# A change to a kernel

A Trainium2 kernel in raw Bass. Each change is traced through the code before it is run; then its result is given, and at the end why.

## The inputs

From the reference program:

~~~python
kernel_name = 'mk_gnn_preln_d1_gnn_r32_3dbe6e'
~~~

The reference program's inputs, by name, type and shape:

~~~text
x: float32 [625, 768]
src: int32 [20000]
dst: int32 [20000]
L0_gnn_W1s: float32 [768, 768]
L0_gnn_b1s: float32 [768]
L0_gnn_W1d: float32 [768, 768]
L0_gnn_b1d: float32 [768]
L0_gnn_attn1: float32 [8, 96]
L0_gnn_ln1_w: float32 [768]
L0_gnn_ln1_b: float32 [768]
L0_gnn_Wos: float32 [768, 768]
L0_gnn_bos: float32 [768]
L0_gnn_Wod: float32 [768, 768]
L0_gnn_bod: float32 [768]
L0_gnn_attno: float32 [1, 768]
L0_gnn_lno_w: float32 [768]
L0_gnn_lno_b: float32 [768]
~~~

## The kernel

This version passes the check below. Parts that the changes do not touch are left out, as marked.

~~~python
import concourse.bass as bass
from concourse import mybir
from contextlib import ExitStack
def gnn_kernel(nc, x, src, dst, W1s, b1s, W1d, b1d, attn1, ln1_w, ln1_b,
               Wos, bos, Wod, bod, attno, lno_w, lno_b, out):
    f32, bf16, i32 = mybir.dt.float32, mybir.dt.bfloat16, mybir.dt.int32
    ALU, ACT, AX = mybir.AluOpType, mybir.ActivationFunctionType, mybir.AxisListType
    ds = bass.ds
    P = 128
    N, D = x.shape
    E = src.shape[0]
    NC = -(-N // P)
    NLAST = N - (NC - 1) * P
    KC = D // P
    H1 = attn1.shape[0]
    G = 4
    QT = -(-((E + (G - 1) * N) // G) // P)
    ROW = D + 8
    HALF = ROW // 2
    EP = 125
    ET = E // EP
    assert EP * ET == E and N <= NC * P and QT * P * G >= E
    LO = 32
    HI = NC * P // LO
    NEG = -1.0e30
    EPS = 1e-5
    RING = 3
    LOOPS = QT // RING
    SIX = 2 * RING
    ITEMS = QT + NC - 1
    src_sorted = nc.dram_tensor("src_sorted", [E + ET, 1], i32).ap()
    src_win = nc.dram_tensor("src_win", [E + 1, G], i32).ap()
    fs_table = [nc.dram_tensor(f"fs_table{l}", [NC * P, ROW], f32).ap() for l in range(2)]
    fd_table = [nc.dram_tensor(f"fd_table{l}", [NC * P, ROW], f32).ap() for l in range(2)]
    h_saved = nc.dram_tensor("h_saved", [P, NC * D], f32).ap()
    ctx = ExitStack()
    with ctx:
        def sb(name, shape, dt=f32):
            return ctx.enter_context(nc.sbuf_tensor(name, shape, dt))
        def sem(name):
            return ctx.enter_context(nc.semaphore(name))
# ... lines 42 to 50 left out
        dstq = sb("dstq", [P, QT])
        ident = sb("ident", [P, P])
# ... lines 53 to 64 left out
        dstT = sb("dstT", [QT, P])
        mnow = sb("mnow", [P, H1])
        ps = ctx.enter_context(nc.psum_tensor("ps", [P, 8, 512], f32))
        psf = ps[:, :, :].rearrange("p b n -> p (b n)")
        vflat = vres[:, :, :].rearrange("p t n -> p (t n)")
        gflat = gring[:, :, :, :].rearrange("p r g n -> p (r g n)")
# ... lines 71 to 73 left out
            def __init__(self, flat):
                self.flat, self.at = flat, 0
# ... lines 76 to 115 left out
        win4 = cv([ET, G], i32)
        ch = Carve(lnwb)
        dst_e = ch([ET], i32)
        dst_n = ch([ET], i32)
# ... lines 120 to 123 left out
        nodecnt = ch([1])
        cx = Carve(xt.rearrange("p a b -> p (a b)"))
        joint = cx([NC, P])
        base = cx([NC, P])
# ... lines 128 to 130 left out
        src_c = ch([1], i32)
        cf = Carve(fflat)
        ohA = cf([2 * NC, P])
        ohB = cf([2 * NC, QT])
        cz = Carve(zflat)
        wB = cz([NC, 3, QT])
        wB2 = cz([NC, QT])
# ... lines 138 to 147 left out
        imp = cx([4, QT])
        ctot = cx([4, QT])
        crun = cx([4, QT])
        q = cx([4, QT])
        qidx = cz([QT])
        e0 = cx([QT])
        left = cx([QT])
        e0i = gmax[:, :, :].rearrange("p t h -> p (t h)")[:, 0:QT].bitcast(i32)
        iota4 = cz([G])
        zeroQ = cz([QT])
        iota_lo = cz([P])
        def combine_views(H):
            cg = Carve(gflat[:, G * ROW:])
            v = {}
            v["brk"] = cg([H * P + 1])
            v["mT"] = cg([H, P])
            v["fwd"] = cg([H, P])
            assert cg.at <= G * ROW
            v["seg"] = cg([H, P])
            v["outer"] = cg([2, P])
            v["edge"] = cg([4, H])
            v["val"] = cg([QT, 2])
            v["dqe"] = cg([QT, 2])
            v["link"] = cg([2 * QT + 1])
            v["sf"] = cg([QT, 2])
            v["sm"] = cg([QT, 2])
            v["back"] = cg([2, H])
            v["w"] = cg([QT, H])
            v["iota"] = cg([P])
            v["hot"] = cg([RING, P])
            v["zrow"] = cg([512], bf16)
            return v
        wts = gflat[:, 0:2 * KC * D].rearrange("p (m k n) -> p m k n", m=2, k=KC)
        edges_in = sem("edges_in")
        x_in = [sem(f"x_in{k}") for k in range(3)]
        pad_ready = sem("pad_ready")
        params_in = [sem(f"params_in{l}") for l in range(2)]
        attn_in = sem("attn_in")
        ln_in = sem("ln_in")
        weights_in = [[sem(f"weights_in{l}_{m}") for m in range(2)] for l in range(2)]
        consts_ready = sem("consts_ready")
        pool_step = sem("pool_step")
        dve_step = sem("dve_step")
# ... lines 191 to 197 left out
        base_in = sem("base_in")
        base_mm = sem("base_mm")
        joint_ready = sem("joint_ready")
        joint_mm = sem("joint_mm")
        pos_ready = sem("pos_ready")
        scattered = sem("scattered")
        turn_done = sem("turn_done")
        order_known = sem("order_known")
        win_in = sem("win_in")
        win4_ready = sem("win4_ready")
        win_stored = sem("win_stored")
        e0_ready = sem("e0_ready")
        srcq_in = sem("srcq_in")
        var_ready = sem("var_ready")
        sd_ready = sem("sd_ready")
        h_ready = [sem(f"h_ready{l}") for l in range(2)]
        norm_ready = sem("norm_ready")
        h_stored = sem("h_stored")
        hT_mm = sem("hT_mm")
        hT_ready = sem("hT_ready")
        proj_mm = sem("proj_mm")
        proj_read = sem("proj_read")
        tbl_ready = sem("tbl_ready")
        tbl_stored = [sem(f"tbl_stored{k}") for k in range(4)]
        prep_done = sem("prep_done")
        idx_ready = [sem(f"idx_ready{l}") for l in range(2)]
        rows_in_a = [[sem(f"rows_in_a{l}_{r}") for r in range(RING)] for l in range(2)]
# ... lines 225 to 230 left out
        prod_ready = [sem(f"prod_ready{l}") for l in range(2)]
        sum_mm = [sem(f"sum_mm{l}") for l in range(2)]
        sum_saved = [sem(f"sum_saved{l}") for l in range(2)]
        seg_in = sem("seg_in")
        seg_mm = sem("seg_mm")
        z_ready = sem("z_ready")
        folded = sem("folded")
        loop_step = [sem(f"loop_step{l}") for l in range(2)]
        gmax_saved = [sem(f"gmax_saved{l}") for l in range(2)]
        w_arg = sem("w_arg")
        w_mm = sem("w_mm")
        w_ready = sem("w_ready")
        wT_ready = sem("wT_ready")
        comb_const = sem("comb_const")
# ... lines 245 to 253 left out
        ACT_EDGES = (G - 1, G)
        PER = (12, 10)
        LATE = (3, 2)
        FOLD = 6
        params = ((W1s, b1s, W1d, b1d, attn1, ln1_w, ln1_b), (Wos, bos, Wod, bod, attno, lno_w, lno_b))
        class Link:
            def __init__(self, eng, s):
                self.eng, self.s, self.n = eng, s, 0
            def __call__(self, ins):
                self.need(self.note(ins))
            def note(self, ins):
                self.n += 1
                ins.then_inc(self.s, 1)
                return self.n
            def need(self, count):
                self.eng.wait_ge(self.s, count)
        def bc(ap, axis, n):
            v = ap.unsqueeze(axis)
            shape = list(v.shape)
            shape[axis] = n
            return v.to_broadcast(shape)
        def stored_target(l, k):
            per_layer = len([n for n in range(2 * NC) if n % 4 == k])
            return 16 * per_layer * (l + 1)
        def kept(c):
            return fflat[:, c * D:(c + 1) * D] if c < RING else zflat[:, (c - RING) * D:(c - RING + 1) * D]
        def gmx(l):
            return gmax[:, :, :] if l == 0 else gmax[:, :, :].rearrange("p t h -> p (t h)")[:, 0:QT].unsqueeze(2)
# ... lines 282 to 292 left out
            def load_biases(l):
                for to, of in ((bias[:, 0, :], params[l][1]), (bias[:, 1, :], params[l][3])):
                    sp.dma_start(to, of.partition_broadcast(P)).then_inc(params_in[l], 16)
            def load_attention(l):
                sp.dma_start(a08[:, :], params[l][4].rearrange("h d -> (h d)").partition_broadcast(P))\
                    .then_inc(attn_in, 16)
            def load_weights(l, which=(0, 1)):
                for m in which:
                    sp.dma_start(wts[:, m, :, :], params[l][2 * m].rearrange("(k p) n -> p k n", p=P))\
                        .then_inc(weights_in[l][m], 16)
# ... lines 303 to 357 left out
        def _(po):
            step = Link(po, pool_step)
            def take_wait(k=0):
                return nc.gpsimd.tensor_tensor(turn[:, k + 1:k + 2], turn[:, 0:1], turn[:, 0:1], ALU.add)
# ... lines 362 to 385 left out
            with po.If(not_sorted > 0):
                with po.Fori(0, ET) as i:
                    po.wait_ge(pos_ready, i + 1)
                    take_wait().then_inc(turn_done, 1)
                    po.indirect_dma_start(src_sorted, bass.IndirectOffsetOnAxis(ap=pos_i[0:EP, :], axis=0),
                                          src_c[0:EP, :], None).then_inc(scattered, 16)
                    po.wait_ge(turn_done, i + 1)
                po.wait_ge(scattered, 16 * ET)
# ... lines 394 to 411 left out
                def sources(t):
                    for j in range(G):
                        po.indirect_dma_start(gring[:, t, j, :], None, fs_table[l],
                                              bass.IndirectOffsetOnAxis(ap=slotidx[:, t, j:j + 1], axis=0))\
                            .then_inc((rows_in_a, rows_in_b)[j // 2][l][t], 16)
                def destinations(t):
                    po.indirect_dma_start(fring[:, t, :], None, fd_table[l],
                                          bass.IndirectOffsetOnAxis(ap=slotidx[:, t, G:G + 1], axis=0))\
                        .then_inc(rows_in_a[l][t], 16)
# ... lines 421 to 430 left out
            def gathers(l, t, u, trip):
# ... lines 432 to 435 left out
                po.wait_ge(idx_ready[l], t * 2 + 2)
                po.wait_ge(sum_mm[l], (t - RING) * G + 2)
                take_wait()
                po.indirect_dma_start(fring[:, u, :], None, fd_table[l],
                                      bass.IndirectOffsetOnAxis(ap=slotidx[:, u, G:G + 1], axis=0))\
                    .then_inc(rows_in_a[l][u], 16)
                for j in range(G):
                    if j == 2:
                        po.wait_ge(sum_mm[l], (t - RING + 1) * G)
                        take_wait(1)
                    po.indirect_dma_start(gring[:, u, j, :], None, fs_table[l],
                                          bass.IndirectOffsetOnAxis(ap=slotidx[:, u, j:j + 1], axis=0))\
                        .then_inc((rows_in_a, rows_in_b)[j // 2][l][u], 16)
            def linear(l, t, u, trip):
                H = heads[l]
                po.wait_ge(rows_in_a[l][u], (trip + 1) * 48)
                po.wait_ge(rows_in_b[l][u], (trip + 1) * 32)
                nc.gpsimd.tensor_tensor(lin[:, u, :, 0:H], gring[:, u, :, D:D + H],
                                        bc(fring[:, u, D:D + H], 1, G), ALU.add).then_inc(lin_step[l], 1)
                po.wait_ge(lin_step[l], t + 1)
                po.wait_ge(prep_done, 1)
                mk = mask[:, ds(t, 1), :].rearrange("p a g -> p (a g)")
                nc.gpsimd.tensor_tensor(lin[:, u, :, 0:H], lin[:, u, :, 0:H],
                                        bc(mk, 2, H), ALU.add).then_inc(lin_ready[l], 1)
            def weigh3(t, u):
                po.wait_ge(exp_done[0], t + 1)
                row = gring[:, u, G - 1, 0:D].rearrange("p (h d) -> p h d", h=H1)
                nc.gpsimd.tensor_tensor(row, row, bc(gring[:, u, G - 1, D:D + H1], 2, D // H1), ALU.mult)\
                    .then_inc(prod3_ready, 1)
            for l in range(2):
# ... lines 466 to 485 left out
                cb = combine_views(heads[l])
                po.wait_ge(sum_mm[l], (QT - 1) * G)
                nc.gpsimd.memset(cb["zrow"][0:1, :], 0.0).then_inc(comb_const, 1)
                nc.gpsimd.iota(cb["iota"], pattern=[[1, P]], base=0, channel_multiplier=0,
# ... lines 490 to 495 left out
        def _(act):
            step = Link(act, act_step)
            def sqrt_var(n, of):
                act.wait_ge(var_ready, n)
                nc.scalar.activation(of, of, ACT.Sqrt).then_inc(sd_ready, 1)
            def copy_hT(l, c):
                act.wait_ge(hT_mm, NC * l + c + 1)
                b = 2 * (c % 2)
                nc.scalar.activation(hT[:, :, c * P:(c + 1) * P],
                                     psf[:, b * 512:b * 512 + D].rearrange("p (k n) -> p k n", k=KC),
                                     ACT.Copy).then_inc(hT_ready, 1)
            def weigh(l, t, u):
                H = heads[l]
# ... lines 509 to 524 left out
            def save(l, t, u):
                act.wait_ge(sum_mm[l], (t + 1) * G)
                b = 2 * u
                row = vres[:, ds(t, 1), :].rearrange("p a n -> p (a n)")
                nc.scalar.activation(row[:, 0:HALF], ps[:, b, 0:HALF], ACT.Copy)
                nc.scalar.activation(row[:, HALF:ROW], ps[:, b + 1, 0:HALF], ACT.Copy).then_inc(sum_saved[l], 1)
            def h_of(c):
                act.wait_ge(norm_ready, c + 1)
                nc.scalar.activation(ht[:, c, :], xt[:, c, :], ACT.Relu, bias=shift[:, c:c + 1],
                                     scale=rstd[:, c:c + 1]).then_inc(h_ready[0], 1)
# ... lines 535 to 544 left out
            for l in range(2):
# ... lines 546 to 559 left out
                cb = combine_views(heads[l])
                act.wait_ge(w_arg, l + 1)
                nc.scalar.activation(cb["mT"][0:QT, :, :], cb["mT"][0:QT, :, :], ACT.Exp).then_inc(wT_ready, 1)
                for c in range(NC):
                    act.wait_ge(mean_ready, NC * l + c + 1)
# ... lines 565 to 573 left out
        def _(ve):
            step = Link(ve, dve_step)
            tt, ts = nc.vector.tensor_tensor, nc.vector.tensor_scalar
            def pick(to, of, less):
                part = picked[:, :]
                step(nc.vector.memset(to[:, :], 0.0))
                for c in range(NC):
                    step(ts(part, chunkof[:, c:c + QT], float(c), None, ALU.is_equal))
                    if less:
                        step(nc.vector.scalar_tensor_tensor(part, of, -less * c, part, ALU.add, ALU.mult))
                    else:
                        step(tt(part, of, part, ALU.mult))
                    step(tt(to[:, c:c + QT], to[:, c:c + QT], part, ALU.add))
            def var_of(c):
                for k in range(2):
                    got = step.note(nc.vector.bn_stats(stats[:, c, 6 * k:6 * k + 6],
                                                       xt[:, c, k * (D // 2):(k + 1) * (D // 2)]))
                return got
            def deviation(c):
                ve.wait_ge(x_in[0 if c == 0 else 2 if c == NC - 1 else 1], 16)
                step.need(var_of(c))
                step(nc.vector.bn_aggr(mv[:, c, :], stats[:, c, :]))
                ts(rstd[:, c:c + 1], mv[:, c, 1:2], EPS, None, ALU.add).then_inc(var_ready, 1)
            def normalizer(c):
                ve.wait_ge(sd_ready, c + 1)
                step(nc.vector.reciprocal(rstd[:, c:c + 1], rstd[:, c:c + 1]))
                nc.vector.scalar_tensor_tensor(shift[:, c:c + 1], mv[:, c, 0:1], -1.0, rstd[:, c:c + 1],
                                               ALU.mult, ALU.mult).then_inc(norm_ready, 1)
            nc.vector.memset(xt[96:P, NC - 1, :], 0.0).then_inc(pad_ready, 1)
            step(nc.vector.memset(zero8, 0.0))
            def table_consts(l):
                ve.wait_ge(attn_in, 16 * (l + 1))
                step(ts(a02, a08[:, :], 0.2, None, ALU.mult))
                step(ts(a08[:, :], a08[:, :], 0.8, None, ALU.mult))
                for k in range(4):
                    step(nc.vector.memset(tbl[:, k, D:ROW], 1.0))
            def table(l, n):
                H = heads[l]
# ... lines 612 to 668 left out
            with ve.If(not_sorted > 0):
                for c in range(NC):
                    ts(rank[:, c, :], ident[:, :], first[:, 0, c:c + 1], None, ALU.mult).then_inc(base_in, 1)
                ve.wait_ge(base_mm, 1)
                nc.vector.tensor_copy(base.rearrange("p a b -> p (a b)"), psf[:, 0:NC * P])\
                    .then_inc(base_in, 1)
                with ve.Fori(0, ET) as i:
# ... lines 676 to 678 left out
                    tt(jd, oh_lo[0:EP, ds(i, 1), :].to_broadcast([EP, HI, LO]),
                       bc(oh_hi[0:EP, ds(i, 1), :].rearrange("p a c -> p (a c)"), 2, LO), ALU.mult).then_inc(joint_ready, 1)
                    ve.wait_ge(joint_mm, i + 1)
                    flat = lambda v: v[0:EP, :, :].rearrange("p a b -> p (a b)")
                    tt(flat(rank), psf[0:EP, 0:NC * P], flat(base), ALU.add).then_inc(base_in, 1)
                    ve.wait_ge(base_in, NC + 2 + i * 7)
                    tt(flat(rank), flat(rank), flat(joint), ALU.mult).then_inc(base_in, 1)
                    ve.wait_ge(base_in, NC + 3 + i * 7)
                    nc.vector.reduce_sum(pos_f[0:EP, :], flat(rank), axis=AX.X).then_inc(base_in, 1)
# ... lines 688 to 692 left out
                    tt(base.rearrange("p a b -> p (a b)"), base.rearrange("p a b -> p (a b)"),
                       psf[:, 1024:1024 + NC * P], ALU.add).then_inc(base_in, 1)
                    ve.wait_ge(base_in, NC + 7 + i * 7)
                    nc.vector.memset(rank[:, 0, 0:1], 0.0).then_inc(base_in, 1)
# ... lines 697 to 700 left out
            step(nc.vector.tensor_copy(posi, posn.rearrange("p a b -> p (a b)")))
            step(ts(posj, posi, P - 1, None, ALU.bitwise_and))
            step(nc.vector.tensor_copy(pdig[:, 0, :], posj))
            step(ts(posi, posi, P.bit_length() - 1, None, ALU.logical_shift_right))
            step(nc.vector.tensor_copy(pdig[:, 1, :], posi))
            step(tt(ohA, bc(iota_lo, 1, 2 * NC), bc(pdig[:, 0, :], 2, P), ALU.is_equal))
            step(tt(ohB, bc(iota_lo[:, 0:QT], 1, 2 * NC), bc(pdig[:, 1, :], 2, QT), ALU.is_equal))
            step(nc.vector.tensor_copy(wB[:, :, 0, :], ohB[:, 0:NC, :]))
            step(tt(wB[:, :, 1, :], ohB[:, 0:NC, :], bc(cnt[:, 0, :], 2, QT), ALU.mult))
            step(tt(wB[:, :, 2, :], ohB[:, 0:NC, :], bc(cnt[:, 1, :], 2, QT), ALU.mult))
            tt(wB2, ohB[:, NC:2 * NC, :], bc(cnt[:, 0, :], 2, QT), ALU.mult).then_inc(prep_in, 1)
            ve.wait_ge(win_in, 32)
            for j in range(G):
# ... lines 714 to 720 left out
            for k in range(4):
                step(nc.vector.tensor_tensor_scan(crun[:, k, :], ctot[:, k, :], zeroQ, 0.0, ALU.add, ALU.add))
            step(tt(crun, crun, ctot, ALU.subtract))
            step(tt(q.rearrange("p a b -> p (a b)"), crun.rearrange("p a b -> p (a b)"), ps[:, 3, 0:4 * QT], ALU.add))
            step(nc.vector.tensor_copy(dstq[:, :], q[:, 0, :]))
            step(ts(dstrow[:, :], q[:, 0, :], float(N - 1), None, ALU.min))
            step(tt(e0, qidx, q[:, 2, :], ALU.subtract))
            step(ts(e0, e0, float(G), None, ALU.mult))
            step(tt(e0, e0, q[:, 1, :], ALU.add))
            step(tt(left, q[:, 3, :], e0, ALU.subtract))
            ts(e0i, e0, float(E), None, ALU.min).then_inc(e0_ready, 1)
            table(0, 1)
            step(tt(mask[:, :, :], bc(iota4, 1, QT), bc(left, 2, G), ALU.is_ge))
            step(ts(mask[:, :, :], mask[:, :, :], NEG, None, ALU.mult))
            step(ts(posi[:, 0:NC], run[:, 1, :], float(QT * P - 1), None, ALU.min))
            step(ts(posi[:, 0:NC], posi[:, 0:NC], P.bit_length() - 1, None, ALU.logical_shift_right))
            step(nc.vector.tensor_copy(pdig[:, 0, 0:NC], posi[:, 0:NC]))
            step(tt(pdig[:, 0, 0:NC], pdig[:, 0, 0:NC], iota_lo[:, 0:NC], ALU.add))
            step(ts(chunkof[:, :], iota_lo[:, 0:ITEMS], pdig[:, 0, 1:2], None, ALU.is_ge))
            for c in range(2, NC):
                step(nc.vector.scalar_tensor_tensor(chunkof[:, :], iota_lo[:, 0:ITEMS], pdig[:, 0, c:c + 1],
                                                    chunkof[:, :], ALU.is_ge, ALU.add))
            step(nc.vector.tensor_copy(items[0:1, 0:ITEMS, 1], chunkof[0:1, :]))
            step(tt(items[0:1, 0:ITEMS, 0], iota_lo[0:1, 0:ITEMS], chunkof[0:1, :], ALU.subtract))
            pick(rel, dstq[:, :], float(P))
            nc.vector.memset(redu[:, :, :], 0.0).then_inc(prep_done, 1)
            def logits(l, t, u, trip, first=False):
                H = heads[l]
                per = PER[l]
                base = t * per - (0 if first else LATE[l])
                k = [0]
                def mark(ins):
                    k[0] += 1
                    ins.then_inc(loop_step[l], 1)
                    return k[0]
                def need(count):
                    ve.wait_ge(loop_step[l], base + count)
                def add(j):
                    return mark(tt(z[:, j % 2, :], gring[:, u, j, 0:D], fring[:, u, 0:D], ALU.add))
                def weigh(j):
                    kw = dict(accum_out=redu[:, j, 0:1]) if l else {}
                    ins = nc.vector.scalar_tensor_tensor(z[:, j % 2, :], z[:, j % 2, :], 0.0, a08[:, :],
                                                         ALU.max, ALU.mult, **kw)
                    if l or j % 2 == 0:
                        return mark(ins)
                    ins.then_inc(z_ready, 1)
                def folded_total(j):
                    return mark(add_folded(j))
                def total(j):
                    return mark(nc.vector.tensor_reduce(redu[:, j, :], z[:, j % 2, :].rearrange("p (h d) -> p h d", h=H),
                                                        axis=AX.X, op=ALU.add))
                ago = not first
                tl, ul = t - 1, (u - 1) % RING
                def logit():
                    ve.wait_ge(lin_ready[l], tl + 1)
                    return mark(tt(lgt[:, :, 0:H], redu[:, :, 0:H], lin[:, ul, :, 0:H], ALU.add))
                def largest():
                    return mark(nc.vector.tensor_reduce(mnow[:, 0:H], lgt[:, :, 0:H].rearrange("p g h -> p h g"),
                                                        axis=AX.X, op=ALU.max))
                ve.wait_ge(rows_in_a[l][u], (trip + 1) * 48)
                if l == 0:
# ... lines 782 to 815 left out
                else:
# ... lines 817 to 840 left out
                    weigh(2)
                assert k[0] == per - (LATE[l] if first else 0)
            def add_folded(j):
                return nc.vector.tensor_reduce(redu[:, j, :], ps[:, 6 + j // 2, 0:D // FOLD].rearrange("p (h n) -> p h n", h=H1),
                                               axis=AX.X, op=ALU.add)
            def finish(l, t, u):
                H = heads[l]
                tt(dlt[:, u, :, 0:H], lgt[:, :, 0:H], bc(mnow[:, 0:H], 1, G), ALU.subtract).then_inc(dlt_ready[l], 1)
                nc.vector.tensor_copy(gmx(l)[:, ds(t, 1), :].rearrange("p a h -> p (a h)"), mnow[:, 0:H])\
                    .then_inc(gmax_saved[l], 1)
            def segments(l):
                H = heads[l]
                cb = combine_views(H)
                T = QT
                dq = dstT[0:T, :]
                brk = cb["brk"]
                b3 = brk[0:T, 0:H * P].rearrange("p (h n) -> p h n", h=H)
                ve.wait_ge(seg_mm, 4 * l + 1)
                step(nc.vector.tensor_copy(dq, ps[0:T, 2, 0:P]))
                ve.wait_ge(sum_mm[l], (QT - 2) * G)
                step(nc.vector.memset(brk[0:T, :], 1.0))
                step(tt(b3[:, :, 1:P], bc(dq[:, 1:P], 1, H), bc(dq[:, 0:P - 1], 1, H), ALU.not_equal))
                step(ts(brk[0:T, :], brk[0:T, :], NEG, None, ALU.mult))
                ve.wait_ge(seg_mm, 4 * l + 2)
                step(nc.vector.tensor_copy(cb["mT"][0:T, :, :].rearrange("p h n -> p (h n)"), psf[0:T, 3072:3072 + H * P]))
                fl = lambda v: v[0:T, :, :].rearrange("p h n -> p (h n)")
                step(nc.vector.tensor_tensor_scan(fl(cb["fwd"]), brk[0:T, 0:H * P], fl(cb["mT"]), NEG, ALU.add, ALU.max))
                ve.wait_ge(sum_mm[l], (QT - 1) * G)
                step(nc.vector.tensor_tensor_scan(fl(cb["seg"])[:, ::-1], brk[0:T, 1:H * P + 1][:, ::-1],
                                                  fl(cb["fwd"])[:, ::-1], NEG, ALU.add, ALU.max))
                for k, at in ((0, 0), (1, P - 1)):
                    step(ts(cb["outer"][0:T, k, :], dq, dq[:, at:at + 1], NEG, ALU.not_equal, ALU.mult))
                    step(nc.vector.tensor_copy(cb["edge"][0:T, k, :], cb["seg"][0:T, :, at]))
                    last = nc.vector.tensor_copy(cb["edge"][0:T, 2 + k, :], dq[:, at:at + 1].to_broadcast([T, H]))
                    if k == 0:
                        step(last)
                last.then_inc(seg_in, 1)
                ve.wait_ge(seg_mm, 4 * l + 3)
                for k in range(2):
                    step(nc.vector.tensor_copy(cb["val"][0:H, :, k], ps[0:H, 5, k * T:(k + 1) * T]))
                    step(nc.vector.tensor_copy(cb["dqe"][0:H, :, k], ps[0:H, 5, (2 + k) * T:(3 + k) * T]))
                fe = lambda v: v[0:H, :, :].rearrange("p t k -> p (t k)")
                link = cb["link"]
                step(nc.vector.memset(link[0:H, :], 1.0))
                step(tt(link[0:H, 1:2 * T], fe(cb["dqe"])[:, 1:2 * T], fe(cb["dqe"])[:, 0:2 * T - 1], ALU.not_equal))
                step(ts(link[0:H, :], link[0:H, :], NEG, None, ALU.mult))
                step(nc.vector.tensor_tensor_scan(fe(cb["sf"]), link[0:H, 0:2 * T], fe(cb["val"]), NEG, ALU.add, ALU.max))
                nc.vector.tensor_tensor_scan(fe(cb["sm"])[:, ::-1], link[0:H, 1:2 * T + 1][:, ::-1],
                                             fe(cb["sf"])[:, ::-1], NEG, ALU.add, ALU.max).then_inc(seg_in, 1)
                ve.wait_ge(seg_mm, 4 * l + 4)
                step(nc.vector.tensor_copy(cb["back"][0:T, :, :].rearrange("p k h -> p (k h)"), ps[0:T, 5, 0:2 * H]))
                for k in range(2):
                    step(tt(cb["fwd"][0:T, :, :], bc(cb["outer"][0:T, k, :], 1, H), bc(cb["back"][0:T, k, :], 2, P), ALU.add))
                    step(tt(cb["seg"][0:T, :, :], cb["seg"][0:T, :, :], cb["fwd"][0:T, :, :], ALU.max))
                tt(cb["mT"][0:T, :, :], cb["mT"][0:T, :, :], cb["seg"][0:T, :, :], ALU.subtract).then_inc(w_arg, 1)
                ve.wait_ge(w_mm, l + 1)
                nc.vector.tensor_copy(cb["w"].rearrange("p t h -> p h t"),
                                      ps[:, 5, P:P + H * T].rearrange("p (h t) -> p h t", h=H)).then_inc(w_ready, 1)
                ve.wait_ge(w_ready, l + 1)
                if l:
                    pick(wsel, cb["w"].rearrange("p t h -> p (t h)"), 0.0)
            def hot(l, i, u, first, scale_tile):
                H = heads[l]
                cb = combine_views(H)
                if scale_tile and l == 0:
                    row = vres[:, ds(i, 1), :].rearrange("p a n -> p (a n)")
                    wt = cb["w"][:, ds(i, 1), :].rearrange("p a h -> p (a h)")
                    fe = row[:, 0:D].rearrange("p (h d) -> p h d", h=H)
                    ve.wait_ge(w_ready, l + 1)
                    tt(fe, fe, bc(wt, 2, D // H), ALU.mult)
                    tt(row[:, D:ROW], row[:, D:ROW], wt, ALU.mult)
                if not first:
                    ve.wait_ge(item_mm[l], i - (RING - 1))
                ve.wait_ge(comb_const, 2 * l + 2)
                if l == 0:
                    last = ts(cb["hot"][:, u, :], cb["iota"], rel[:, ds(i, 1)], None, ALU.is_equal)
                else:
                    last = ts(cb["hot"][:, u, :], cb["iota"], rel[:, ds(i, 1)], wsel[:, ds(i, 1)],
                              ALU.is_equal, ALU.mult)
                last.then_inc(hot_ready[l], 1)
            def nodes(l):
                H = heads[l]
                ve.wait_ge(item_mm[l], ITEMS)
                dcol = psf[:, NC * D:NC * D + NC * 8].rearrange("p (c h) -> p c h", h=8)[:, :, 0:H]
                dn = den[:, :, 0:H]
                step(ts(dn, dcol, 1e-30, None, ALU.max))
                step(nc.vector.reciprocal(dn, dn))
                for c in range(NC):
                    pc = psf[:, c * D:(c + 1) * D].rearrange("p (h d) -> p h d", h=H)
                    tt(xt[:, c, :].rearrange("p (h d) -> p h d", h=H), pc, bc(dn[:, c, :], 2, D // H), ALU.mult)\
                        .then_inc(mean_ready, 1)
                ve.wait_ge(kept_in, (32, 32 + 16 * (1 + NC - RING))[l])
                for c in range(NC + 1):
                    b = c - 1
                    if c < NC:
                        v = xt[:, c, :]
                        ve.wait_ge(mean_ready, NC * l + c + 1)
                        ve.wait_ge(elu_exp, NC * l + c + 1)
                        now = step.note(nc.vector.scalar_tensor_tensor(v, v, 0.0, expneg[:, c, :], ALU.max, ALU.add))
                    if c:
                        w = xt[:, b, :]
                        ve.wait_ge(sd_ready, NC * (l + 1) + b + 1)
                        ago = step.note(nc.vector.reciprocal(rstd[:, b:c], rstd[:, b:c]))
                    if c < NC:
                        step.need(now)
# ... lines 946 to 969 left out
                    if c < NC:
                        step.need(now)
                        ts(rstd[:, c:c + 1], mv[:, c, 1:2], EPS, None, ALU.add).then_inc(var_ready, 1)
                    if l == 0 and c >= NC - 2 and c < NC:
                        if c == NC - 2:
                            table_consts(1)
                        table(1, c - (NC - 2))
            for l in range(2):
# ... lines 978 to 994 left out
                nc.vector.tensor_reduce(mnow[:, 0:H], lgt[:, :, 0:H].rearrange("p g h -> p h g"),
                                        axis=AX.X, op=ALU.max).then_inc(loop_step[l], 1)
                ve.wait_ge(loop_step[l], n + 2)
                finish(l, QT - 1, u)
# ... lines 999 to 1008 left out
        def _(te):
            mm = nc.tensor.matmul
            def transposes(l, c):
                te.wait_ge(h_ready[l], c + 1)
                if c >= 2:
                    te.wait_ge(hT_ready, NC * l + c - 1)
                for k in range(KC):
                    b = 2 * (c % 2) * 512 + k * P
                    last = nc.tensor.transpose(psf[:, b:b + P], ht[:, c, k * P:(k + 1) * P], ident[:, :])
                last.then_inc(hT_mm, 1)
            def project(l, n):
                c, m = n // 2, n % 2
                te.wait_ge(weights_in[l][m], 16)
                te.wait_ge(hT_ready, NC * l + c + 1)
                if n >= 2:
                    te.wait_ge(proj_read, 2 * NC * l + n - 1)
                b = 4 + 2 * (n % 2)
                for hf in range(2):
                    for k in range(KC):
                        last = mm(ps[:, b + hf, 0:D // 2], hT[:, k, c * P:(c + 1) * P],
                                  wts[:, m, k, hf * (D // 2):(hf + 1) * (D // 2)],
                                  start=(k == 0), stop=(k == KC - 1))
                last.then_inc(proj_mm, 1)
# ... lines 1032 to 1051 left out
            with te.If(not_sorted > 0):
                te.wait_ge(base_in, NC)
                for c in range(NC):
                    last = mm(psf[:, c * P:(c + 1) * P], ones, rank[:, c, :], start=True, stop=True)
                last.then_inc(base_mm, 1)
                with te.Fori(0, ET) as i:
                    te.wait_ge(joint_ready, i + 1)
                    te.wait_ge(base_in, NC + 1)
                    fj = joint[0:EP, :, :].rearrange("p a b -> p (a b)")
                    for lhs, at, m in ((tri_strict[0:EP, 0:EP], 0, EP), (ones[0:EP, :], 1024, P)):
                        mm(psf[0:m, at:at + 512], lhs, fj[:, 0:512], start=True, stop=True)
                        last = mm(psf[0:m, at + 512:at + NC * P], lhs, fj[:, 512:NC * P], start=True, stop=True)
                    last.then_inc(joint_mm, 1)
            with te.Else():
# ... lines 1066 to 1068 left out
            for c in range(NC):
                mm(ps[:, 0, 0:3 * QT], ohA[:, c, :], wB[:, c, :, :].rearrange("p a b -> p (a b)"),
                   start=(c == 0), stop=(c == NC - 1))
            for c in range(NC):
                last = mm(ps[:, 1, 0:QT], ohA[:, NC + c, :], wB2[:, c, :], start=(c == 0), stop=(c == NC - 1))
            last.then_inc(prep_mm, 1)
            te.wait_ge(prep_in, 4)
            fi = imp.rearrange("p a b -> p (a b)")
            mm(ps[:, 2, 0:4 * QT], ones, fi, start=True, stop=True)
            mm(ps[:, 3, 0:4 * QT], tri_incl, fi, start=True, stop=True).then_inc(prep_mm, 1)
            project(0, 2)
            te.wait_ge(e0_ready, 1)
            transposes(0, 2)
            def fold(t, half):
                te.wait_ge(z_ready, t * 2 + (1 + half))
                parts = z[:, 1, :].rearrange("p (h f n) -> p f h n", h=H1, f=FOLD)
                to = ps[:, 6 + half, 0:D // FOLD].rearrange("p (h n) -> p h n", h=H1)
                for f in range(FOLD):
                    last = mm(to, ident[:, :], parts[:, f, :, :], start=(f == 0), stop=(f == FOLD - 1))
                last.then_inc(folded, 1)
            def add_edge(l, t, u, j, first=False):
                if j == 0 and not first:
                    te.wait_ge(sum_saved[l], t - (RING - 1))
                if j < ACT_EDGES[l]:
                    te.wait_ge(prod_ready[l], t * ACT_EDGES[l] + (j + 1))
                else:
                    te.wait_ge(prod3_ready, t + 1)
                for hf in range(2):
                    last = mm(ps[:, 2 * u + hf, 0:HALF], ident[:, :], gring[:, u, j, hf * HALF:(hf + 1) * HALF],
                              start=(j == 0), stop=(j == G - 1), skip_group_check=True)
                last.then_inc(sum_mm[l], 1)
            def sums(l, t, u, first=False):
                if l == 0:
                    fold(t + 1, 0)
                if not (first and u == 0):
                    add_edge(l, t - 1, (u - 1) % RING, G - 1)
                add_edge(l, t, u, 0, first)
                if l == 0:
                    fold(t + 1, 1)
                add_edge(l, t, u, 1)
                add_edge(l, t, u, 2)
            def item_trip(l, i0, n):
                why = "the items are made on the chip within these bounds"
                _, where = nc.values_load_multi_w_load_instructions(
                    items[0:1, ds(i0, n), :].rearrange("p i k -> p (i k)"), engines=(mybir.EngineType.PE,),
                    min_val=0, max_val=QT - 1, skip_runtime_bounds_check_because=why)
                for u in range(n):
                    C = nc.s_assert_within(where[2 * u + 1], 0, NC - 1, skip_runtime_bounds_check_because=why)
                    item(l, i0 + u, u % RING, where[2 * u], C)
            def item(l, i, u, T, C):
                cb = combine_views(heads[l])
                te.wait_ge(hot_ready[l], i + 1)
                te.wait_ge(comb_const, 2 * l + 2)
                row = vres[:, ds(T, 1), :].rearrange("p a n -> p (a n)")
                third = D // 3
                for k in range(3):
                    mm(psf[:, ds(C * D + k * third, third)], cb["hot"][:, u, :], row[:, k * third:(k + 1) * third],
                       start=False, stop=False, skip_group_check=True)
                dn = row[:, D:ROW] if l == 0 else row[:, D + 1:D + 2]
                mm(psf[:, ds(C * 8 + NC * D, dn.shape[1])], cb["hot"][:, u, :], dn,
                   start=False, stop=False, skip_group_check=True).then_inc(item_mm[l], 1)
            for l in range(2):
                H = heads[l]
                if l:
                    transposes(l, 0)
                for n in range((3, 0)[l], 2 * NC):
                    project(l, n)
                    if n % 2 == 0 and n // 2 + 1 < NC:
                        transposes(l, n // 2 + 1)
                te.wait_ge(proj_read, 2 * NC * (l + 1))
                if l == 0:
                    fold(0, 0)
                    fold(0, 1)
                for t in range(RING):
                    sums(l, t, t, True)
                with te.Fori(1, LOOPS) as i:
                    for u in range(RING):
                        sums(l, i * RING + u, u)
                add_edge(l, QT - 2, (QT - 2) % RING, G - 1)
                cb = combine_views(H)
                assert QT == LOOPS * RING + 1
                te.wait_ge(sum_saved[l], QT - 2)
                nc.tensor.transpose(ps[0:QT, 2, 0:P], dstq[:, :], ident[:, :]).then_inc(seg_mm, 1)
                te.wait_ge(gmax_saved[l], QT)
                for h in range(H):
                    last = nc.tensor.transpose(psf[0:QT, 3072 + h * P:3072 + (h + 1) * P], gmx(l)[:, :, h], ident[:, :])
                last.then_inc(seg_mm, 1)
                for j in range(G):
                    add_edge(l, QT - 1, 0, j)
                te.wait_ge(sum_saved[l], QT)
                te.wait_ge(seg_in, 2 * l + 1)
                for k in range(4):
                    last = nc.tensor.transpose(ps[0:H, 5, k * QT:(k + 1) * QT], cb["edge"][0:QT, k, :], ident[0:QT, 0:QT])
                last.then_inc(seg_mm, 1)
                te.wait_ge(seg_in, 2 * l + 2)
                for k in range(2):
                    last = nc.tensor.transpose(ps[0:QT, 5, k * H:(k + 1) * H], cb["sm"][0:H, :, k], ident[0:H, 0:H])
                last.then_inc(seg_mm, 1)
                te.wait_ge(comb_const, 2 * l + 1)
                def clear(b):
                    mm(ps[:, b, :], cb["zrow"][0:1, 0:P], cb["zrow"][0:1, :], start=True, stop=False,
                       skip_group_check=True)
                for b in (0, 1, 2, 3, 4, 6, 7):
                    clear(b)
                te.wait_ge(wT_ready, l + 1)
                for h in range(H):
                    last = nc.tensor.transpose(ps[:, 5, P + h * QT:P + (h + 1) * QT], cb["mT"][0:QT, h, :], ident[0:QT, 0:QT])
                last.then_inc(w_mm, 1)
                te.wait_ge(w_ready, l + 1)
                clear(5)
                item_trip(l, 0, SIX)
                with te.Fori(1, ITEMS // SIX) as i:
                    item_trip(l, i * SIX, SIX)
                item_trip(l, ITEMS // SIX * SIX, ITEMS % SIX)
_INS = ['x', 'src', 'dst', 'L0_gnn_W1s', 'L0_gnn_b1s', 'L0_gnn_W1d', 'L0_gnn_b1d', 'L0_gnn_attn1', 'L0_gnn_ln1_w',
        'L0_gnn_ln1_b', 'L0_gnn_Wos', 'L0_gnn_bos', 'L0_gnn_Wod', 'L0_gnn_bod', 'L0_gnn_attno', 'L0_gnn_lno_w',
        'L0_gnn_lno_b']
def kernel(**inputs):
    import numpy as _np
    import concourse.bacc as _bacc
    from concourse import mybir as _mybir
# ... lines 1190 to 1192 left out
    for name in _INS:
        a = _np.ascontiguousarray(inputs[name])
        arrays[f"in_{name}_dram"] = a
        args.append(nc.dram_tensor(f"in_{name}_dram", a.shape, _mybir.dt.from_np(a.dtype), kind="ExternalInput").ap())
    out = nc.dram_tensor("out_0_dram", inputs['x'].shape, _mybir.dt.float32, kind="ExternalOutput").ap()
# ... lines 1198 to 1201 left out
~~~

## The check

Each version is built for the chip and then run in the instruction-level simulator with its race detector on. The run must end, and the outputs must be finite and agree with the reference within bounds. A version can fail by a data race, a semaphore race, a deadlock, NaN or inf, wrong values, a read of memory that it has not written, or a refusal by the build. The simulator fills memory that was never written with NaN and refuses most reads of bytes that still belong to an earlier tile. The race detector takes semaphore waits and drains, with what follows from them, as order. Queue order serves between TensorE's matmuls and transposes, except in the row-tile case below; on another engine it does not order a compute instruction's write after an earlier compute instruction's read, whatever the distance. It also counts as data races, when nothing orders them, two engines on one PSUM bank and 32-partition quadrant, reads included; two matmuls from different row tiles of one tiling mode into one bank and quadrant; and two Pool instructions in which different Q7 cores both read or both write the same 16 partitions, the cores being counted from each operand's start partition. A wait on an engine's compute instruction covers its earlier compute instructions. Most reads of SBUF or PSUM bytes last written under another tensor's name are refused, padding included.

## Change 1, to the kernel above

~~~diff
--- before.py
+++ after.py
@@ -157,23 +157,25 @@
         zeroQ = cz([QT])
         iota_lo = cz([P])
         def combine_views(H):
-            cg = Carve(gflat[:, G * ROW:])
+            cg = Carve(gflat[:, G * ROW:2 * G * ROW])
             v = {}
             v["brk"] = cg([H * P + 1])
-            v["mT"] = cg([H, P])
             v["fwd"] = cg([H, P])
-            assert cg.at <= G * ROW
-            v["seg"] = cg([H, P])
             v["outer"] = cg([2, P])
-            v["edge"] = cg([4, H])
-            v["val"] = cg([QT, 2])
+            v["change"] = cg([P + 1])
+            v["edgeq"] = cg([2, H])
+            v["edge"] = cg([2, H])
             v["dqe"] = cg([QT, 2])
             v["link"] = cg([2 * QT + 1])
+            v["val"] = cg([QT, 2])
             v["sf"] = cg([QT, 2])
             v["sm"] = cg([QT, 2])
             v["back"] = cg([2, H])
+            v["iota"] = cg([P])
+            cg = Carve(gflat[:, 2 * G * ROW:])
+            v["mT"] = cg([H, P])
+            v["seg"] = cg([H, P])
             v["w"] = cg([QT, H])
-            v["iota"] = cg([P])
             v["hot"] = cg([RING, P])
             v["zrow"] = cg([512], bf16)
             return v
@@ -207,6 +209,7 @@
         win4_ready = sem("win4_ready")
         win_stored = sem("win_stored")
         e0_ready = sem("e0_ready")
+        dst_mm = sem("dst_mm")
         srcq_in = sem("srcq_in")
         var_ready = sem("var_ready")
         sd_ready = sem("sd_ready")
@@ -743,6 +746,8 @@
             step(nc.vector.tensor_copy(items[0:1, 0:ITEMS, 1], chunkof[0:1, :]))
             step(tt(items[0:1, 0:ITEMS, 0], iota_lo[0:1, 0:ITEMS], chunkof[0:1, :], ALU.subtract))
             pick(rel, dstq[:, :], float(P))
+            ve.wait_ge(dst_mm, 1)
+            step(nc.vector.tensor_copy(dstT[:, :], ps[0:QT, 2, 0:P]))
             nc.vector.memset(redu[:, :, :], 0.0).then_inc(prep_done, 1)
             def logits(l, t, u, trip, first=False):
                 H = heads[l]
@@ -852,50 +857,61 @@
                 H = heads[l]
                 cb = combine_views(H)
                 T = QT
-                dq = dstT[0:T, :]
-                brk = cb["brk"]
-                b3 = brk[0:T, 0:H * P].rearrange("p (h n) -> p h n", h=H)
+                dq = dstT[:, :]
+                brk, change, link = cb["brk"], cb["change"], cb["link"]
+                fl = lambda v: v[0:T, :, :].rearrange("p h n -> p (h n)")
+                fe = lambda v: v[0:H, :, :].rearrange("p t k -> p (t k)")
+                mx = psf[0:T, 3072:3072 + H * P]
+                ve.wait_ge(sum_mm[l], (QT - 2) * G)
+                step(nc.vector.memset(change[0:T, :], 1.0))
+                step(tt(change[0:T, 1:P], dq[:, 1:P], dq[:, 0:P - 1], ALU.not_equal))
+                step(ts(change[0:T, :], change[0:T, :], NEG, None, ALU.mult))
+                for k, at in ((0, 0), (1, P - 1)):
+                    last = nc.vector.tensor_copy(cb["edgeq"][0:T, k, :], dq[:, at:at + 1].to_broadcast([T, H]))
+                    if k == 0:
+                        step.note(last)
+                last.then_inc(seg_in, 1)
+                step.note(nc.vector.tensor_copy(brk[0:T, 0:H * P].rearrange("p (h n) -> p h n", h=H),
+                                                bc(change[0:T, 0:P], 1, H)))
+                step.note(nc.vector.tensor_copy(brk[0:T, H * P:H * P + 1], change[0:T, P:P + 1]))
+                for k, at in ((0, 0), (1, P - 1)):
+                    got = step.note(ts(cb["outer"][0:T, k, :], dq, dq[:, at:at + 1], NEG, ALU.not_equal, ALU.mult))
+                step.need(got)
                 ve.wait_ge(seg_mm, 4 * l + 1)
-                step(nc.vector.tensor_copy(dq, ps[0:T, 2, 0:P]))
-                ve.wait_ge(sum_mm[l], (QT - 2) * G)
-                step(nc.vector.memset(brk[0:T, :], 1.0))
-                step(tt(b3[:, :, 1:P], bc(dq[:, 1:P], 1, H), bc(dq[:, 0:P - 1], 1, H), ALU.not_equal))
-                step(ts(brk[0:T, :], brk[0:T, :], NEG, None, ALU.mult))
-                ve.wait_ge(seg_mm, 4 * l + 2)
-                step(nc.vector.tensor_copy(cb["mT"][0:T, :, :].rearrange("p h n -> p (h n)"), psf[0:T, 3072:3072 + H * P]))
-                fl = lambda v: v[0:T, :, :].rearrange("p h n -> p (h n)")
-                step(nc.vector.tensor_tensor_scan(fl(cb["fwd"]), brk[0:T, 0:H * P], fl(cb["mT"]), NEG, ALU.add, ALU.max))
+                step(nc.vector.tensor_tensor_scan(fl(cb["fwd"]), brk[0:T, 0:H * P], mx, NEG, ALU.add, ALU.max))
                 ve.wait_ge(sum_mm[l], (QT - 1) * G)
                 step(nc.vector.tensor_tensor_scan(fl(cb["seg"])[:, ::-1], brk[0:T, 1:H * P + 1][:, ::-1],
                                                   fl(cb["fwd"])[:, ::-1], NEG, ALU.add, ALU.max))
-                for k, at in ((0, 0), (1, P - 1)):
-                    step(ts(cb["outer"][0:T, k, :], dq, dq[:, at:at + 1], NEG, ALU.not_equal, ALU.mult))
-                    step(nc.vector.tensor_copy(cb["edge"][0:T, k, :], cb["seg"][0:T, :, at]))
-                    last = nc.vector.tensor_copy(cb["edge"][0:T, 2 + k, :], dq[:, at:at + 1].to_broadcast([T, H]))
-                    if k == 0:
-                        step(last)
-                last.then_inc(seg_in, 1)
+                step.note(nc.vector.tensor_copy(cb["edge"][0:T, 0, :], cb["seg"][0:T, :, 0]))
+                nc.vector.tensor_copy(cb["edge"][0:T, 1, :], cb["seg"][0:T, :, P - 1]).then_inc(seg_in, 1)
+                ve.wait_ge(seg_mm, 4 * l + 2)
+                step.note(nc.vector.memset(link[0:H, :], 1.0))
+                for k in range(2):
+                    got = step.note(nc.vector.tensor_copy(cb["dqe"][0:H, :, k], ps[0:H, 3, k * T:(k + 1) * T]))
+                step.need(got)
+                step(tt(link[0:H, 1:2 * T], fe(cb["dqe"])[:, 1:2 * T], fe(cb["dqe"])[:, 0:2 * T - 1], ALU.not_equal))
+                step.note(ts(link[0:H, :], link[0:H, :], NEG, None, ALU.mult))
                 ve.wait_ge(seg_mm, 4 * l + 3)
                 for k in range(2):
-                    step(nc.vector.tensor_copy(cb["val"][0:H, :, k], ps[0:H, 5, k * T:(k + 1) * T]))
-                    step(nc.vector.tensor_copy(cb["dqe"][0:H, :, k], ps[0:H, 5, (2 + k) * T:(3 + k) * T]))
-                fe = lambda v: v[0:H, :, :].rearrange("p t k -> p (t k)")
-                link = cb["link"]
-                step(nc.vector.memset(link[0:H, :], 1.0))
-                step(tt(link[0:H, 1:2 * T], fe(cb["dqe"])[:, 1:2 * T], fe(cb["dqe"])[:, 0:2 * T - 1], ALU.not_equal))
-                step(ts(link[0:H, :], link[0:H, :], NEG, None, ALU.mult))
+                    got = step.note(nc.vector.tensor_copy(cb["val"][0:H, :, k], ps[0:H, 2, k * T:(k + 1) * T]))
+                step.need(got)
                 step(nc.vector.tensor_tensor_scan(fe(cb["sf"]), link[0:H, 0:2 * T], fe(cb["val"]), NEG, ALU.add, ALU.max))
                 nc.vector.tensor_tensor_scan(fe(cb["sm"])[:, ::-1], link[0:H, 1:2 * T + 1][:, ::-1],
                                              fe(cb["sf"])[:, ::-1], NEG, ALU.add, ALU.max).then_inc(seg_in, 1)
                 ve.wait_ge(seg_mm, 4 * l + 4)
-                step(nc.vector.tensor_copy(cb["back"][0:T, :, :].rearrange("p k h -> p (k h)"), ps[0:T, 5, 0:2 * H]))
+                step(nc.vector.tensor_copy(cb["back"][0:T, :, :].rearrange("p k h -> p (k h)"), ps[0:T, 2, 256:256 + 2 * H]))
                 for k in range(2):
-                    step(tt(cb["fwd"][0:T, :, :], bc(cb["outer"][0:T, k, :], 1, H), bc(cb["back"][0:T, k, :], 2, P), ALU.add))
-                    step(tt(cb["seg"][0:T, :, :], cb["seg"][0:T, :, :], cb["fwd"][0:T, :, :], ALU.max))
-                tt(cb["mT"][0:T, :, :], cb["mT"][0:T, :, :], cb["seg"][0:T, :, :], ALU.subtract).then_inc(w_arg, 1)
+                    if k:
+                        step.need(got)
+                    for h in range(H):
+                        seg = cb["seg"][0:T, h, :]
+                        got = step.note(nc.vector.scalar_tensor_tensor(seg, cb["outer"][0:T, k, :], cb["back"][0:T, k, h:h + 1],
+                                                                       seg, ALU.add, ALU.max))
+                step.need(got)
+                tt(fl(cb["mT"]), mx, fl(cb["seg"]), ALU.subtract).then_inc(w_arg, 1)
                 ve.wait_ge(w_mm, l + 1)
                 nc.vector.tensor_copy(cb["w"].rearrange("p t h -> p h t"),
-                                      ps[:, 5, P:P + H * T].rearrange("p (h t) -> p h t", h=H)).then_inc(w_ready, 1)
+                                      ps[:, 5, 0:H * T].rearrange("p (h t) -> p h t", h=H)).then_inc(w_ready, 1)
                 ve.wait_ge(w_ready, l + 1)
                 if l:
                     pick(wsel, cb["w"].rearrange("p t h -> p (t h)"), 0.0)
@@ -1078,6 +1094,7 @@
             mm(ps[:, 3, 0:4 * QT], tri_incl, fi, start=True, stop=True).then_inc(prep_mm, 1)
             project(0, 2)
             te.wait_ge(e0_ready, 1)
+            nc.tensor.transpose(ps[0:QT, 2, 0:P], dstq[:, :], ident[:, :]).then_inc(dst_mm, 1)
             transposes(0, 2)
             def fold(t, half):
                 te.wait_ge(z_ready, t * 2 + (1 + half))
@@ -1133,6 +1150,8 @@
                     transposes(l, 0)
                 for n in range((3, 0)[l], 2 * NC):
                     project(l, n)
+                    if l == 0 and n == 4:
+                        te.wait_ge(prep_done, 1)
                     if n % 2 == 0 and n // 2 + 1 < NC:
                         transposes(l, n // 2 + 1)
                 te.wait_ge(proj_read, 2 * NC * (l + 1))
@@ -1147,33 +1166,40 @@
                 add_edge(l, QT - 2, (QT - 2) % RING, G - 1)
                 cb = combine_views(H)
                 assert QT == LOOPS * RING + 1
-                te.wait_ge(sum_saved[l], QT - 2)
-                nc.tensor.transpose(ps[0:QT, 2, 0:P], dstq[:, :], ident[:, :]).then_inc(seg_mm, 1)
                 te.wait_ge(gmax_saved[l], QT)
                 for h in range(H):
                     last = nc.tensor.transpose(psf[0:QT, 3072 + h * P:3072 + (h + 1) * P], gmx(l)[:, :, h], ident[:, :])
                 last.then_inc(seg_mm, 1)
-                for j in range(G):
-                    add_edge(l, QT - 1, 0, j)
-                te.wait_ge(sum_saved[l], QT)
-                te.wait_ge(seg_in, 2 * l + 1)
-                for k in range(4):
-                    last = nc.tensor.transpose(ps[0:H, 5, k * QT:(k + 1) * QT], cb["edge"][0:QT, k, :], ident[0:QT, 0:QT])
+                te.wait_ge(sum_saved[l], QT - 2)
+                te.wait_ge(seg_in, 3 * l + 1)
+                for k in range(2):
+                    last = nc.tensor.transpose(ps[0:H, 3, k * QT:(k + 1) * QT], cb["edgeq"][0:QT, k, :], ident[0:QT, 0:QT])
                 last.then_inc(seg_mm, 1)
-                te.wait_ge(seg_in, 2 * l + 2)
+                add_edge(l, QT - 1, 0, 0)
+                add_edge(l, QT - 1, 0, 1)
+                te.wait_ge(seg_in, 3 * l + 2)
                 for k in range(2):
-                    last = nc.tensor.transpose(ps[0:QT, 5, k * H:(k + 1) * H], cb["sm"][0:H, :, k], ident[0:H, 0:H])
+                    last = nc.tensor.transpose(ps[0:H, 2, k * QT:(k + 1) * QT], cb["edge"][0:QT, k, :], ident[0:QT, 0:QT])
+                last.then_inc(seg_mm, 1)
+                add_edge(l, QT - 1, 0, 2)
+                add_edge(l, QT - 1, 0, 3)
+                te.wait_ge(seg_in, 3 * l + 3)
+                for k in range(2):
+                    last = nc.tensor.transpose(ps[0:QT, 2, 256 + k * H:256 + (k + 1) * H], cb["sm"][0:H, :, k], ident[0:H, 0:H])
                 last.then_inc(seg_mm, 1)
                 te.wait_ge(comb_const, 2 * l + 1)
+                te.wait_ge(sum_saved[l], QT)
                 def clear(b):
                     mm(ps[:, b, :], cb["zrow"][0:1, 0:P], cb["zrow"][0:1, :], start=True, stop=False,
                        skip_group_check=True)
-                for b in (0, 1, 2, 3, 4, 6, 7):
+                for b in (0, 1, 3, 4):
                     clear(b)
                 te.wait_ge(wT_ready, l + 1)
                 for h in range(H):
-                    last = nc.tensor.transpose(ps[:, 5, P + h * QT:P + (h + 1) * QT], cb["mT"][0:QT, h, :], ident[0:QT, 0:QT])
+                    last = nc.tensor.transpose(ps[:, 5, h * QT:(h + 1) * QT], cb["mT"][0:QT, h, :], ident[0:QT, 0:QT])
                 last.then_inc(w_mm, 1)
+                for b in (2, 6, 7):
+                    clear(b)
                 te.wait_ge(w_ready, l + 1)
                 clear(5)
                 item_trip(l, 0, SIX)
~~~

### Trace

1. Hunks in order.
- `combine_views`: two carves, slot 1 (`G*ROW:2*G*ROW`) and slot 2 of `gring`. New `change`, `edgeq`; `edge` shrinks; `mT`, `seg`, `w`, `hot`, `zrow` go to slot 2 and `iota` to slot 1.
- New semaphore `dst_mm`.
- DVE preparation: wait `dst_mm`, copy bank 2 into `dstT`, then `prep_done`.
- `segments`: rewritten. Maxima are read straight from banks 6-7, `seg_in` rises three times per layer, `dqe` comes from bank 3, `val` and `back` from bank 2, `w` from bank 5 column 0.
- TE preparation: transpose of `dstq` into bank 2.
- TE projections: wait `prep_done` at l=0, n=4.
- TE tail: transposes interleaved with the last tile's `add_edge`, clears regrouped.

2. Sizes. `psf[:, 1024:1024+NC*P]`, the item banks and `third = D // 3` fit D=768, ROW=776, NC=5, H1=8, G*ROW=3104 floats. The old `P + H*T` within bank 5 bounds T=QT at 48. Slot 1: brk 1025, fwd 1024, outer 256, change 129, edgeq+edge 32, dqe/link/val/sf/sm 10T+1, back 16, iota 128: 2611+10T, at most 3091. Slot 2: 1024+1024+8T+384+256 = 2688+8T, at most 3072. Both fit in 3104. `Carve.__call__` is left out, but each call asks for a size of a kind already used.

3. Is each slot free when first written? `assert QT == LOOPS * RING + 1` puts tile QT-1 in slot 0, QT-2 in slot 2 and QT-3 in slot 1. The first slot-1 write, `memset(change)`, follows `sum_mm >= (QT-2)*G`, so tiles up to QT-3 are summed. Slot 2's first DVE write, `seg`, follows `sum_mm >= (QT-1)*G`, which covers QT-2. Pool's `zrow` (slot 2) and `iota` (slot 1) follow the same count. The last tile's rows lie in slot 0 alone, so interleaving its `add_edge` with the views overlaps nothing.

4. Could layer 1's weights land on the moved views? `wts` m=0 covers floats 0 to 4607 of `gflat`, the first 1504 of slot 1: brk and part of fwd, both dead after the reversed `seg` scan. The old `mT` lay at 4129 to 5152 and lived until the `w_mm` transposes, so any load safe for it is late enough here. `iota` sits past 2483 in slot 1, outside m=0. The SP waits themselves are left out.

5. Preparation. TE waits `e0_ready`, which follows `step(tensor_copy(dstq...))` on DVE, then transposes `dstq` to `ps[0:QT,2,0:P]`. Does anyone still read bank 2? ACT's `copy_hT(0,1)` read banks 2-3; `project(0,2)` waits `hT_ready >= 2` earlier in TE's stream. The totals in bank 2 feed `ctot` (reading lines left out), and `crun`, `q` and `e0` depend on it before `e0_ready`. No open reader remains.

6. Next writer of bank 2: `transposes(0,2)` has b=0, banks 0-1; `project` n=3 uses 6-7, n=4 uses 4-5; `transposes(0,3)` has b=1024, banks 2-3. The new `te.wait_ge(prep_done, 1)` stands between n=4 and c=3, and `prep_done` follows the stepped copy into `dstT`. Does it deadlock? DVE needs `dst_mm` for it, and TE issues that right after `e0_ready`, itself before DVE's wait. `project(0,3)` needs `proj_read >= 2`, from `table(0,1)`, printed ahead of the `dst_mm` wait. Even if `table(0,2)` were elsewhere in the left-out lines, `prep_done` needs nothing from TE past `dst_mm`. No cycle.

7. `dstT` is a tensor of its own, written over [QT,P] in full and read in both layers; every printed access to it is in these two places.

8. DVE start of `segments`, l=0. `change` is memset, compared on 1:P, multiplied by NEG, each with a `step` wait, so change[0] and change[P] are NEG. brk is H copies of change[0:P] plus change[P]: the old values exactly. `edgeq` copies depend on `dstT` only; the second raises `seg_in` to 1, and a wait on it covers the first. The two brk copies and the two `outer` ops are only noted, then `step.need(got)` waits on the last count.

9. `tensor_tensor_scan(fwd, brk, mx)`: one SBUF input and one PSUM input. The Trainium skill's PSUM page allows a VectorE instruction at most one tensor input from PSUM, and that is met; the later `tt(mT, mx, seg)` also has one. `mx` is fp32 across banks 6-7, and the advanced-details page says trn2 reads several banks in one instruction. `seg_mm >= 4l+1` is now the maxima transposes, the first increment in TE's tail. Good.

10. Counts, l=0 then l=1: TE's `seg_mm` is 1/5 maxima, 2/6 edgeq, 3/7 edge, 4/8 sm. DVE's waits 4l+1 to 4l+4 precede reads of 6-7, bank 3, bank 2, bank 2 column 256. DVE's `seg_in` is 1/4 edgeq, 2/5 edge, 3/6 sm; TE waits 3l+1, 3l+2, 3l+3. Match.

11. Walk for a hang. TE, after `add_edge(QT-2, 3)`, needs `gmax_saved` QT (from `finish`, before `segments`), then `sum_saved` QT-2 and `seg_in` 1. DVE's sum_mm need, (QT-2)*G, is already issued. Then add_edge 0,1 need only ACT products. `seg_in` 2 needs maxima and `sum_mm` (QT-1)*G, both issued. add_edge 2,3 need products, Pool's included at l=0. `seg_in` 3 needs `seg_mm` 3, issued before them. `sum_saved` QT comes after add_edge 3. The walk ends.

12. PSUM conflicts. Bank 3 (edgeq transposes): `sum_saved >= QT-2` means ACT finished tile QT-3 in banks 2-3. DVE reads bank 3 while TE writes 0-2: separate banks. Bank 2: `val` is read before `seg_in` 3, and TE writes the sm transposes after it. `clear(3)` follows `seg_in` 3, after the `dqe` reads. Banks 0,1,4,5 are free by `sum_saved >= QT`.

13. Do the clears of 2, 6, 7 race with DVE's `back` and `mx` reads? Both reads precede `w_arg`; ACT's Exp waits it and raises `wT_ready`; TE waits that before the `w` transposes, and the clears come later. DVE reads bank 5 meanwhile, a different bank, and `clear(5)` waits `w_ready`. All eight banks are still cleared before `item_trip`.

14. Does a bank-2 transpose disturb the open sums? The last tile accumulates in banks 0-1 and a zero region is one bank, so no. All operands start at partition 0, so row tiles do not differ there.

15. `scalar_tensor_tensor(seg_h, outer_k, back[k,h], seg_h, add, max)` gives max(outer+back, seg), the old pair of ops. `back` is stepped; k=1 waits for k=0's last op. Is the in-place write ordered after the edge copies that read `seg`? Those raised `seg_in` 2, TE answered with `seg_mm` 3, and DVE waited it. Heads write disjoint rows. The final subtraction waits `got` and takes untouched maxima, as the old copy in `mT` did.

16. link: memset and both `dqe` copies are covered by `need(got)`, the compare is stepped, and the noted multiply precedes the `val` copies whose count is waited before the `sf` scan. `dqe`, `val`, `link` are wholly written before being read.

17. Weighing. Riskiest new access: bank 2 used early for `dstT`, closed by `te.wait_ge(prep_done, 1)`; next, banks 6-7 kept live to `w_arg`, closed by `te.wait_ge(wT_ready, l + 1)`. No fault was found; what remains is SP and Pool lines left out. The forecast is a pass.

Verdict before the run: it passes the check (chance of passing: 88 in 100).

### Result

The version passed the check.

## Why change 1 passed

A near version failed with a data race:

~~~text
PsumBankConflict: PSUM bank conflict (core 0): PE WRITE(ps) and the earlier DVE READ(ps) both use PSUM bank 3, partitions 0-31, and nothing orders them: the earlier instruction is DVE instruction #863 and engine PE is only synchronized with DVE instructions through #860.
Prior Instruction I-2206 : DVE TensorCopy out=[dt.float32@gring_set+5571:[[9312, 8], [2, 43]]] in=[dt.float32@ps_set+1579:[[4096, 8], [1, 43]]]  update:S[dve_step]++1
[cut]
~~~

From that version to this one (the hunks that bear on the fault; 3 others are left out):

~~~diff
--- before.py
+++ after.py
@@ -894,5 +894,5 @@
                 ve.wait_ge(seg_mm, 4 * l + 3)
                 for k in range(2):
-                    got = step.note(nc.vector.tensor_copy(cb["val"][0:H, :, k], ps[0:H, 3, (2 + k) * T:(3 + k) * T]))
+                    got = step.note(nc.vector.tensor_copy(cb["val"][0:H, :, k], ps[0:H, 2, k * T:(k + 1) * T]))
                 step.need(got)
                 step(nc.vector.tensor_tensor_scan(fe(cb["sf"]), link[0:H, 0:2 * T], fe(cb["val"]), NEG, ALU.add, ALU.max))
@@ -1180,5 +1180,5 @@
                 te.wait_ge(seg_in, 3 * l + 2)
                 for k in range(2):
-                    last = nc.tensor.transpose(ps[0:H, 3, (2 + k) * QT:(3 + k) * QT], cb["edge"][0:QT, k, :], ident[0:QT, 0:QT])
+                    last = nc.tensor.transpose(ps[0:H, 2, k * QT:(k + 1) * QT], cb["edge"][0:QT, k, :], ident[0:QT, 0:QT])
                 last.then_inc(seg_mm, 1)
                 add_edge(l, QT - 1, 0, 2)
@@ -1193,5 +1193,5 @@
                     mm(ps[:, b, :], cb["zrow"][0:1, 0:P], cb["zrow"][0:1, :], start=True, stop=False,
                        skip_group_check=True)
-                for b in (0, 1, 2, 4):
+                for b in (0, 1, 3, 4):
                     clear(b)
                 te.wait_ge(wT_ready, l + 1)
~~~

The place where it could most easily break is bank 3 in `segments`. After raising `seg_in` for the edge copies, DVE still reads `dqe` from `ps[0:H, 3, k * T:(k + 1) * T]`. TE needs only `te.wait_ge(seg_in, 3 * l + 2)` before the edge transposes, so nothing orders those two.

What keeps it right is the target `ps[0:H, 2, k * QT:(k + 1) * QT]`, another bank. TE next writes bank 3 in `clear(3)`, behind `te.wait_ge(seg_in, 3 * l + 3)`, which DVE raises after the `dqe` reads. Bank 2 is free because `te.wait_ge(sum_saved[l], QT - 2)` covers tile QT-3, which used banks 2 and 3.

The near version put the edge transposes in bank 3. Its message names a DVE TensorCopy reading `ps_set+1579`: 1579 - 1536 = 43, so QT is 43 and this is the k=1 `dqe` read. The output `gring_set+5571` agrees: 3104 + 2466 + 1. PE was synchronized through #860, and #863 is three later: link memset, `dqe` k=0, `dqe` k=1. The PE instruction is cut off; the edge transposes are the likely writer.

Disjoint columns do not help. The rule, from the check and the Trainium skill's PSUM page alike, counts bank and 32-partition quadrant, reads included.

The trace in hindsight. The forecast was right. Step 12 decided it: "DVE reads bank 3 while TE writes 0-2: separate banks", with `clear(3)` after `seg_in` 3. Step 17 nevertheless ranked other accesses as riskiest and passed over this one.

With QT 43, the sums of step 2 become 3041 and 3032 of 3104 floats, so both carves fit.

Step 4 examined only weights m=0; m=1 covers floats 4608 to 9215, which hold `iota` and most of slot 2, and the SP waits are left out. Step 5 relied on left-out `ctot` lines. The pass settles both doubts for the simulated run, not for the chip.

To carry over. When PSUM scratch is moved between banks and transposes are interleaved with another engine's reads, check for each TensorE write that its semaphore wait covers every earlier read of that bank and quadrant, whatever the columns.
